# A change to a kernel

A Trainium2 kernel in Tile for eight cores. Each change is traced through the code before it is run; then its result is given, and at the end why.

## The inputs

From the reference program:

~~~python
kernel_name = 'mk_recurrent_d1_jaxref_r8_216fce'
_drawn_inputs = setup_float32
def setup_float32(seed: int=0):
    np.random.seed(seed)
    _w = jnp.asarray
    def _L0_attn_setup():
        import jax, jax.numpy as jnp
        import numpy as np
        B, T, C, H = (2, 256, 256, 16)
        HD = C // H
        BASE = 10000.0
        def _rope_tables(seq_len, d):
            p = jnp.arange(d // 2, dtype=jnp.float32)
            theta = jnp.power(BASE, -2.0 ** p / d)
            pos = jnp.arange(1, seq_len + 1, dtype=jnp.float32)[:, None]
            c = pos * theta
            ang = jnp.concatenate([c, c], axis=-1)
            return (jnp.cos(ang), jnp.sin(ang))
        def _rope(x):
            d = x.shape[-1]
            cos, sin = _rope_tables(x.shape[-2], d)
            half = d // 2
            x_rot = jnp.concatenate([-x[..., half:], x[..., :half]], axis=-1)
            return x * cos + x_rot * sin
        key = jax.random.key(0)
        k1, k2, k3 = jax.random.split(key, 3)
        x = jax.random.normal(k1, (B, T, C), dtype=jnp.float32)
        Wqkv = jax.random.normal(k2, (3 * C, C), dtype=jnp.float32) * 0.02
        bqkv = jnp.zeros((3 * C,), dtype=jnp.float32)
        Wo = jax.random.normal(k3, (C, C), dtype=jnp.float32) * 0.02
        bo = jnp.zeros((C,), dtype=jnp.float32)
        return {'x': x, 'Wqkv': Wqkv, 'bqkv': bqkv, 'Wo': Wo, 'bo': bo}
    _L0_attn_in = _L0_attn_setup()
    def _L0_ffn_setup():
        import math
        import jax, jax.numpy as jnp
        import numpy as np
        DIM = 256
        RANK = 8
        B, T = (4, 512)
        def _orthogonal(key, n):
            a = jax.random.normal(key, (n, n), dtype=jnp.float32)
            q, r = jnp.linalg.qr(a)
            q = q * jnp.sign(jnp.diagonal(r))[None, :]
            return q
        key = jax.random.key(0)
        kx, kf = jax.random.split(key)
        x = jax.random.normal(kx, (B, T, DIM), dtype=jnp.float32)
        fkeys = jax.random.split(kf, RANK)
        factors = jnp.stack([_orthogonal(fkeys[r], DIM) * (r + 1) ** (-0.5) for r in range(RANK)])
        bias = jnp.zeros((DIM,), dtype=jnp.float32)
        return {'x': x, 'factors': factors, 'bias': bias}
    _L0_ffn_in = _L0_ffn_setup()
    _d = {'L0_attn_x': _L0_attn_in['x'], 'L0_attn_Wqkv': _L0_attn_in['Wqkv'], 'L0_attn_bqkv': _L0_attn_in['bqkv'], 'L0_attn_Wo': _L0_attn_in['Wo'], 'L0_attn_bo': _L0_attn_in['bo'], 'L0_ffn_factors': _L0_ffn_in['factors'], 'L0_ffn_bias': _L0_ffn_in['bias']}
    _x0 = _d['L0_attn_x']
    _d['L0_attn_x'] = jax.random.normal(jax.random.fold_in(jax.random.key(0), 1), (4, 512, 256), dtype=_x0.dtype)
    del _x0
    return _d
def setup_float32(seed=0):
    import zlib
    import numpy as np
    out = dict(_drawn_inputs(seed))
    spreads = {'L0_attn_bqkv': (0.0, 0.754), 'L0_attn_bo': (0.0, 0.397), 'L0_ffn_bias': (0.0, 0.8)}
    factors = {'L0_attn_Wqkv': 8.0, 'L0_attn_Wo': 4.974}
    for name, (base, spread) in spreads.items():
        noise = np.random.default_rng([zlib.crc32(name.encode()), seed]).standard_normal(out[name].shape)
        drawn = base * np.exp(spread * noise) if base else spread * noise
        out[name] = jnp.asarray(drawn.astype(out[name].dtype))
    for name, factor in factors.items():
        out[name] = (out[name] * factor).astype(out[name].dtype)
    return out
def setup_inputs():
    return {k: jnp.asarray(v).astype(jnp.bfloat16) for k, v in setup_float32(0).items()}
~~~

## The kernel

This version passes the check below.

~~~python
import numpy as np
import ml_dtypes
import concourse.bass as bass
from concourse import mybir
from concourse.libnrt import PhysicalAddress, get_dma_mask_from_physical, logical_to_physical_core_id
F32 = mybir.dt.float32
BF = mybir.dt.bfloat16
F16 = mybir.dt.float16
AF = mybir.ActivationFunctionType
OP = mybir.AluOpType
AX = mybir.AxisListType
PSUM = bass.MemoryType.PSUM
POOL = mybir.EngineType.Pool
MROW = 22
def input_shard_spec():
    return {"L0_attn_x": (("core_a", "core_b"), None, None)}
def _consts():
    ident = np.eye(128)
    sel = np.zeros((128, 256))
    for h in range(8):
        base = (h // 4) * 128 + (h % 4) * 32
        for e in range(16):
            sel[h * 16 + e, base + e] = 1.0
        for d in range(8):
            sel[h * 16 + d + 8, base + 16 + d] = -1.0
            sel[h * 16 + d, base + 16 + d + 8] = 1.0
    for j in range(8):
        sel[:, 32 * j + MROW] = 0.0
    dup = np.zeros((128, 128))
    for a in range(128):
        for b in range(128):
            if a // 32 == b // 32 and a % 16 == b % 16 and a % 32 != MROW and b % 32 != MROW:
                dup[a, b] = 0.25
    neg = np.zeros((128, 4))
    neg[MROW::32, 2:] = -1.0
    p = np.arange(8, dtype=np.float32)
    theta = np.power(np.float32(10000.0), (-(np.float32(2.0) ** p) / np.float32(16))).astype(np.float32)
    pos = np.arange(1, 513, dtype=np.float32)[:, None]
    c = (pos * theta).astype(np.float32)
    ang = np.concatenate([c, c], axis=-1).astype(np.float64)
    tab = np.zeros((128, 512))
    for j in range(4):
        tab[32 * j:32 * j + 16] = np.cos(ang).T
        tab[32 * j + 16:32 * j + 32] = np.sin(ang).T
        tab[32 * j + MROW] = 1.0
    mains, tabs = [], []
    for par in range(2):
        row = np.concatenate([np.arange(par, 128, 2), np.arange(1 - par, 128, 2)])
        perm = np.zeros((128, 128))
        perm[row, np.arange(128)] = 1.0
        mask = np.where(row[None, :] > row[:, None], -1.0e30, 0.0)
        mains.append(np.concatenate([ident, sel, dup, mask, perm, neg], axis=1))
        tabs.append(tab.reshape(128, 4, 128)[:, :, row].reshape(128, 512))
    return np.stack(mains).astype(ml_dtypes.bfloat16), np.stack(tabs).astype(np.float16)
def _peer(arm, r):
    base = arm.logical - arm.logical % 8
    phys = logical_to_physical_core_id(base + r, arm.node_id_4)
    here = int(arm) % 128
    return (PhysicalAddress.from_phys(phys, node_id=arm.node_id_4), get_dma_mask_from_physical(here, phys),
            bin(get_dma_mask_from_physical(phys, here)).count("1"))
def kernel(tc, ins, outs):
    nc = tc.nc
    x = ins["L0_attn_x"]
    wqkv, bqkv = ins["L0_attn_Wqkv"], ins["L0_attn_bqkv"]
    wo, bo = ins["L0_attn_Wo"], ins["L0_attn_bo"]
    fac, fb = ins["L0_ffn_factors"], ins["L0_ffn_bias"]
    out = outs[0]
    main_np, tab_np = _consts()
    main_d = nc.inline_tensor(main_np, name="c_main")
    tab_d = nc.inline_tensor(tab_np, name="c_tab")
    hp_g = nc.gpsimd.partition_id() % 2
    hp_s = nc.sync.partition_id() % 2
    hp_a = nc.scalar.partition_id() % 2
    with tc.tile_pool(name="sb", bufs=1) as sb, \
            tc.tile_pool(name="p1", bufs=2, space=PSUM) as pp1, \
            tc.tile_pool(name="p2", bufs=3, space=PSUM) as pp2, \
            tc.tile_pool(name="pym", bufs=1, space=PSUM) as pym:
        xr = sb.tile([128, 4, 256], BF, name="xr")
        cm = sb.tile([128, 772], BF, name="cm")
        wr = sb.tile([128, 3, 256], BF, name="wr")
        bcol = sb.tile([128, 4], BF, name="bcol")
        tab = sb.tile([128, 512], F16, name="tab")
        fr = sb.tile([128, 2, 8, 256], BF, name="fr")
        wor = sb.tile([128, 2, 2, 128], BF, name="wor")
        fbr = sb.tile([128, 256], BF, name="fbr")
        bor = sb.tile([128, 256], BF, name="bor")
        xq = sb.tile([128, 2, 256], BF, name="xq")
        ident = cm[:, 0:128]
        sel = cm[:, 128:384]
        dup = cm[:, 384:512]
        mask = cm[:, 512:640]
        perm = cm[:, 640:768]
        neg = cm[:, 768:772]
        ones = sb.tile([128, 128], BF, name="ones")
        half = sb.tile([128, 128], BF, name="half")
        mxp = [sb.tile([128, 2, 128], BF, name=f"mxp{t}") for t in range(4)]
        vt = sb.tile([128, 4, 8, 17], BF, name="vt")
        maskw = sb.tile([128, 512], BF, name="maskw")
        eps = sb.tile([128, 1], F32, name="eps")
        gat = {t: sb.tile([128, 8, 256], BF, name=f"gat{t}") for t in (1, 2, 3, 0)}
        yr = {t: sb.tile([128, 64], BF, name=f"yr{t}") for t in (1, 2, 3, 0)}
        yt = {t: sb.tile([128, 2, 64], BF, name=f"yt{t}") for t in (1, 2, 3, 0)}
        nc.gpsimd.memset(vt[:, :, :, 16:17], 1.0)
        nc.gpsimd.memset(fbr[:], 0.0)
        nc.gpsimd.memset(bor[:], 0.0)
        nc.gpsimd.memset(ones[:], 1.0)
        nc.gpsimd.memset(half[:], 0.5)
        nc.gpsimd.memset(maskw[:, 0:384], 0.0)
        nc.gpsimd.dma_start(out=bcol[:, 3:4], in_=bqkv.rearrange("(s two p) -> p s two", two=2, p=128)[:, 2, bass.ds(1 - hp_g, 1)],
                            allow_slow_non_contiguous=True)
        for t2 in range(2):
            nc.gpsimd.dma_start(
                out=xq[64 * t2:64 * t2 + 64],
                in_=x.rearrange("one (tp t2 q hh) c -> t2 q (one tp) hh c", tp=2, t2=2, hh=2)[t2][:, :, bass.ds(hp_g, 1), :].rearrange("q a o c -> q a (o c)"))
        nc.gpsimd.dma_start(out=fbr[0:1, :], in_=fb[:].unsqueeze(0))
        nc.gpsimd.dma_start(out=bor[0:1, :], in_=bo[:].unsqueeze(0))
        for t in (1, 2, 3, 0):
            pr = slice(64 * (t % 2), 64 * (t % 2) + 64)
            nc.gpsimd.memset(gat[t][pr].bitcast(F32), 0.0)
        def wrow(s, cc):
            return wr[:, s, cc * 128:(cc + 1) * 128]
        wqk = sb.tile([128, 2, 2, 256], BF, name="wqk")
        wv = sb.tile([128, 2, 128], BF, name="wv")
        wot = sb.tile([128, 2, 256], BF, name="wot")
        bpos = sb.tile([128, 4], F32, name="bpos")
        xn = sb.tile([128, 4, 256], BF, name="xn")
        st = sb.tile([128, 4, 6], F32, name="st")
        mv = sb.tile([128, 4, 2], F32, name="mv")
        rs = sb.tile([128, 4], F32, name="rs")
        xnt = sb.tile([128, 2, 512], BF, name="xnt")
        xno = sb.tile([128, 2, 2, 128], BF, name="xno")
        qs = sb.tile([128, 2, 512], BF, name="qs")
        ks = sb.tile([128, 2, 512], BF, name="ks")
        qd = sb.tile([128, 2, 512], BF, name="qd")
        fsum = sb.tile([128, 2, 256], BF, name="fsum")
        th = sb.tile([128, 2, 256], F32, name="th")
        hh = sb.tile([128, 2, 256], F32, name="hh")
        g2t = sb.tile([128, 2, 256], F32, name="g2t")
        xg = sb.tile([128, 2, 256], F32, name="xg")
        cb = sb.tile([128, 256], F32, name="cb")
        junk = [sb.tile([128, 512], BF, name=f"junk{i}") for i in range(4)]
        zer = sb.tile([128, 512], BF, name="zer")
        ym = pym.tile([128, 512], F32, name="ym")
        qp2 = ym[:, 136:392]
        def fill(n_):
            for _ in range(n_):
                nc.tensor.matmul(ym[:], zer[:, 0:128], zer[:], start=True, stop=True)
        def stat(t):
            nc.vector.bn_stats(st[:, t], xr[:, t])
        def aggr(t):
            nc.vector.bn_aggr(mv[:, t], st[:, t])
        def rstd(hf):
            hs = slice(2 * hf, 2 * hf + 2)
            nc.scalar.activation(rs[:, hs], mv[:, hs, 1], AF.Sqrt, bias=eps[:])
            nc.vector.reciprocal(rs[:, hs], rs[:, hs])
        def norm(t):
            nc.vector.tensor_scalar(xn[:, t], xr[:, t], mv[:, t, 0:1], rs[:, t:t + 1], OP.subtract, OP.mult)
        def xtr(hf):
            xp = pp2.tile([128, 2, 256], F32, tag="s2", name="xp")
            for t in range(2):
                for cc in range(2):
                    nc.tensor.matmul(xp[:, cc, t * 128:(t + 1) * 128], xn[:, 2 * hf + t, cc * 128:(cc + 1) * 128], perm, start=True, stop=True)
            nc.scalar.copy(xnt[:, :, 256 * hf:256 * hf + 256], xp[:])
        def proj(s, hf):
            c = slice(256 * hf, 256 * hf + 256)
            if hf == 0:
                pj = pp1.tile([128, 2, 512], F32, tag="s1", name="pj")
                pjs = [pj[:, g, 0:256] for g in range(2)]
            else:
                pjs = [pp2.tile([128, 256], F32, tag="s2", name="pj")[:] for g in range(2)]
            for g in range(2):
                for cc in range(2):
                    nc.tensor.matmul(pjs[g], wqk[:, s, cc, g * 128:(g + 1) * 128], xnt[:, cc, c],
                                     start=(cc == 0), stop=(cc == 1))
            return pjs
        def rope(s, hf, pjs):
            c = slice(256 * hf, 256 * hf + 256)
            dst = (qs, ks)[s]
            for g in range(2):
                nc.vector.scalar_tensor_tensor(dst[:, g, c], pjs[g], bpos[:, 2 * s + g:2 * s + g + 1], tab[:, c], OP.add, OP.mult)
        def rope1(s, pjs):
            dst = (qs, ks)[s]
            for g in range(2):
                qf = sb.tile([128, 256], F32, name=f"qf{s}{g}")
                nc.scalar.activation(qf[:], pjs[g], AF.Identity, bias=bpos[:, 2 * s + g:2 * s + g + 1])
                nc.gpsimd.tensor_tensor(dst[:, g, 256:512], qf[:], tab[:, 256:512], OP.mult)
        def double(hf):
            c = slice(256 * hf, 256 * hf + 256)
            qdp = pp2.tile([128, 2, 256], F32, tag="s2", name="qdp")
            for g in range(2):
                nc.tensor.matmul(qdp[:, g], dup, qs[:, g, c], start=True, stop=True)
            nc.scalar.copy(qd[:, :, c], qdp[:])
        def vproj(hf):
            vps = pp2.tile([128, 2, 128], F32, tag="s2", name="vps")
            for kl in range(2):
                kb = 2 * hf + kl
                for cc in range(2):
                    nc.tensor.matmul(vps[:, kl], xnt[:, cc, kb * 128:(kb + 1) * 128], wv[:, cc], start=(cc == 0), stop=(cc == 1))
            nc.scalar.copy(vt[:, 2 * hf:2 * hf + 2, :, 0:16], vps[:].rearrange("p k (h d) -> p k h d", h=8))
        def fadd():
            fps = pp2.tile([128, 2, 256], F32, tag="s2", name="fps")
            for r in range(8):
                nc.tensor.matmul(fps[:], ident, fr[:, :, r, :], start=(r == 0), stop=(r == 7))
            return fps
        def gate0():
            for cc in range(2):
                nc.gpsimd.tensor_copy(xno[:, cc].rearrange("p tp (t2 q) -> p (tp t2) q", t2=2),
                                      xnt[:, cc].rearrange("p (t hh q) -> p t hh q", hh=2, q=64)[:, :, 0, :])
        def gate1():
            hps = pp2.tile([128, 2, 256], F32, tag="s2", name="hps")
            for tp in range(2):
                for cc in range(2):
                    nc.tensor.matmul(hps[:, tp], xno[:, cc, tp], fsum[:, cc], start=(cc == 0), stop=False)
                nc.tensor.matmul(hps[:, tp], ones[:], fbr[:], start=False, stop=True)
            nc.scalar.activation(th[:], hps[:], AF.Tanh, scale=0.5)
            nc.scalar.copy(hh[:], hps[:])
            nc.gpsimd.tensor_tensor(th[:], th[:], hh[:], OP.mult)
            nc.gpsimd.tensor_tensor(g2t[:], th[:], hh[:], OP.add)
        def wotr():
            wps = pp2.tile([128, 2, 256], BF, tag="s2", name="wps")
            for cc in range(2):
                for rb in range(2):
                    nc.tensor.transpose(wps[:, cc, rb * 128:(rb + 1) * 128], wor[:, rb, cc], ident)
            nc.scalar.mul(wot[:], wps[:], 0.5)
        def gate2():
            cps = pp2.tile([128, 256], F32, tag="s2", name="cps")
            for cc in range(2):
                nc.tensor.matmul(cps[:], bcol[:, 2 + cc:3 + cc].to_broadcast([128, 128]), wot[:, cc], start=(cc == 0), stop=False)
            nc.tensor.matmul(cps[:], half[:], bor[:], start=False, stop=True)
            nc.scalar.copy(cb[:], cps[:])
            nc.gpsimd.tensor_tensor(xg[:], g2t[:], cb[:].unsqueeze(1).to_broadcast([128, 2, 256]), OP.mult)
            nc.gpsimd.tensor_tensor(xg[:], xg[:], xq[:], OP.add)
        units = [(1, (0, 1)), (3, (0,)), (3, (1,)), (2, (0,)), (2, (1,)), (0, (0, 1))]
        n = len(units)
        pairs = [(i, p) for i in range(n) for p in range(2)]
        s1t, s2t, qd2, pts, ybs = {}, {}, {}, {}, {}
        ybase = {1: 0, 3: 376, 2: 0, 0: 376}
        def yvw(t):
            return ym[:, ybase[t]:ybase[t] + 136].rearrange("p (h d) -> p h d", h=8)
        def S1(m):
            i, p = pairs[m]
            t, gs = units[i]
            nk = 128 * (t + 1)
            ps = s1t[m] = pp1.tile([128, 2, 512], F32, tag="s1", name="s1")
            for gi, g in enumerate(gs):
                for j in (2 * p, 2 * p + 1):
                    r = slice(32 * j, 32 * j + 32)
                    nc.tensor.matmul(ps[:, j % 2, gi * nk:gi * nk + nk], qd[r, g, 128 * t:128 * t + 128], ks[r, g, 0:nk],
                                     start=(gi == 0), stop=True, skip_group_check=True)
        def M1(m):
            i, p = pairs[m]
            t, gs = units[i]
            if len(gs) == 2:
                for jl in range(2):
                    for gi in range(2):
                        c0 = 128 * (t + 1) * gi + 128 * t
                        nc.tensor.matmul(s1t[m][:, jl, c0:c0 + 128], ident, mask, start=False, stop=True, skip_group_check=True)
        def red(m):
            i, p = pairs[m]
            t, gs = units[i]
            nk = 128 * (t + 1)
            if len(gs) == 2:
                mo = mxp[t][:].rearrange("p g (j e) -> p j g e", e=32)[:, 2 * p:2 * p + 2, :, MROW]
                nc.vector.tensor_reduce(mo, s1t[m][:, :, 0:2 * nk].rearrange("p j (g k) -> p j g k", g=2), AX.X, OP.max)
            else:
                for j in (2 * p, 2 * p + 1):
                    nc.vector.tensor_tensor_reduce(junk[j][:, 0:nk], s1t[m][:, j % 2, 0:nk], maskw[:, 512 - nk:512], 1.0, -3.0e38,
                                                   OP.add, OP.max, mxp[t][:, gs[0], 32 * j + MROW:32 * j + MROW + 1])
        def qmax(i):
            t, gs = units[i]
            ng = len(gs)
            for gi, g in enumerate(gs):
                o_ = qp2[:, gi * 128:gi * 128 + 128]
                nc.tensor.matmul(o_, dup, qs[:, g, 128 * t:128 * t + 128], start=True, stop=False)
                nc.tensor.matmul(o_, mxp[t][:, g], ident, start=False, stop=True)
            qd2[i] = sb.tile([128, ng, 128], BF, name=f"qd2{i}")
            nc.scalar.copy(qd2[i][:].rearrange("p g q -> p (g q)"), qp2[:, 0:128 * ng])
            pts[i] = sb.tile([128, 4, ng, 128 * (t + 1)], BF, name=f"pt{i}")
        def S2(m):
            i, p = pairs[m]
            t, gs = units[i]
            nk = 128 * (t + 1)
            js = (2 * p, 2 * p + 1)
            for j in js:
                s2t[i, j] = pp2.tile([128, 512], F32, tag="s2", name="s2")
            for gi, g in enumerate(gs):
                for kb in range(t + 1):
                    for j in js:
                        r = slice(32 * j, 32 * j + 32)
                        c0 = gi * nk + 128 * kb
                        nc.tensor.matmul(s2t[i, j][:, c0:c0 + 128], ks[r, g, kb * 128:(kb + 1) * 128], qd2[i][r, gi, :],
                                         start=(gi == 0 and kb == 0), stop=True, skip_group_check=True)
        def M2(m):
            i, p = pairs[m]
            t, gs = units[i]
            nk = 128 * (t + 1)
            for j in (2 * p, 2 * p + 1):
                for gi in range(len(gs)):
                    c0 = gi * nk + 128 * t
                    nc.tensor.matmul(s2t[i, j][:, c0:c0 + 128], mask, ident, start=False, stop=True, skip_group_check=True)
                w = nk * len(gs)
                nc.scalar.activation(pts[i][:, j].rearrange("p g k -> p (g k)"), s2t[i, j][:, 0:w], AF.Exp)
        def pv(m):
            i, p = pairs[m]
            t, gs = units[i]
            for j in (2 * p, 2 * p + 1):
                for gi, g in enumerate(gs):
                    for kb in range(t + 1):
                        nc.tensor.matmul(yvw(t)[:, 4 * g + j, :], pts[i][:, j, gi, kb * 128:(kb + 1) * 128], vt[:, kb, 4 * g + j, :],
                                         start=(kb == 0), stop=(kb == t), skip_group_check=True)
        def fin1a(t):
            rl = sb.tile([128, 8], F32, name=f"rl{t}")
            nc.vector.reciprocal(rl[:], yvw(t)[:, :, 16])
            yb = ybs[t] = sb.tile([128, 8, 16], BF, name=f"yb{t}")
            nc.vector.tensor_tensor(yb[:], yvw(t)[:, :, 0:16], rl[:].unsqueeze(2).to_broadcast([128, 8, 16]), OP.mult)
        def fin1b(t):
            ytp = ym[:, 264:328].bitcast(BF)
            nc.tensor.transpose(ytp, ybs[t][:].rearrange("p h d -> p (h d)"), ident)
            nc.scalar.copy(yt[t][:].rearrange("p a b -> p (a b)"), ytp)
        def exch(k, cc_):
            for arm in tc.SwitchCoreId([POOL], n=128):
                me = arm.logical % 8
                to, dmask, n_in = _peer(arm, me ^ 1)
                cc_.remote_dma(yr[k][:], yt[k][:, 1, :], remote_sem=cc_.sems[k], pid=to.pnc, routing_id=to.rid, dma_engine_mask=dmask)
                cc_.wait_inc(cc_.sems[k], n_in, acquire=[yr[k][:]])
        spss, tmps = {}, {}
        def rows(k):
            return slice(64 * (k % 2), 64 * (k % 2) + 64)
        def fin2a(k):
            pr = rows(k)
            sps = spss[k] = pp2.tile([128, 256], F32, tag="s2", name="sps")
            nc.tensor.matmul(sps[pr], yt[k][:, 0, :], wot[:, 0], start=True, stop=False)
            nc.tensor.matmul(sps[pr], yr[k][:], wot[:, 1], start=False, stop=True)
        def fin2b(k):
            pr, tp = rows(k), k // 2
            tmp = sb.tile([128, 256], F32, name=f"tmp{k}")
            if k != 0:
                nc.scalar.copy(tmp[pr], spss[k][pr])
                nc.gpsimd.tensor_tensor(tmp[pr], tmp[pr], g2t[pr, tp], OP.mult)
                nc.gpsimd.tensor_tensor(gat[k][pr, 0, :], tmp[pr], xg[pr, tp], OP.add)
            else:
                nc.vector.tensor_tensor(tmp[pr], spss[k][pr], g2t[pr, tp], OP.mult)
                nc.vector.tensor_tensor(gat[k][pr, 0, :], tmp[pr], xg[pr, tp], OP.add)
        def gather(k, cc_):
            pr = rows(k)
            for arm in tc.SwitchCoreId([POOL], n=128):
                me = arm.logical % 8
                to, dmask, _ = _peer(arm, 0)
                if me == 0:
                    cc_.wait_inc(cc_.sems[4 + k], sum(_peer(arm, r)[2] for r in range(1, 8)), acquire=[gat[k][:]])
                else:
                    cc_.remote_dma(gat[k][pr, me, :], gat[k][pr, 0, :], remote_sem=cc_.sems[4 + k], pid=to.pnc, routing_id=to.rid,
                                   dma_engine_mask=dmask)
            ov = out.rearrange("b (t q hh) c -> t q b hh c", t=4, hh=2)
            nc.sync.dma_start(out=ov[k], in_=gat[k][pr].rearrange("p (b hh) c -> p b hh c", hh=2))
        ENG = mybir.EngineType
        with tc.collective(replica_groups=[list(range(8))], shared_outs=[gt[:] for gt in gat.values()] + [yy[:] for yy in yr.values()], sems=8) as cc_, \
                tc.manual_schedule(engines={ENG.PE, ENG.Activation, ENG.DVE}):
            xv = x.rearrange("one (t p) c -> p (one t) c", p=128)
            nc.sync.dma_start(out=xr[:, 0:2], in_=xv[:, 0:2])
            nc.sync.dma_start(out=xr[:, 2:4], in_=xv[:, 2:4])
            nc.scalar.preload_act_table(AF.Sqrt)
            nc.scalar.dma_start(out=cm[:], in_=main_d[bass.ds(hp_a, 1), :, :].rearrange("o p c -> p (o c)"))
            wv_ = wqkv.rearrange("(s two p) c -> p s two c", two=2, p=128)
            nc.sync.dma_start(out=wr[:], in_=wv_[:, :, bass.ds(hp_s, 1), :].rearrange("p s o c -> p s (o c)"))
            bv_ = bqkv.rearrange("(s two p) -> p s two", two=2, p=128)
            nc.scalar.dma_start(out=bcol[:, 0:3], in_=bv_[:, :, bass.ds(hp_a, 1)].rearrange("p s o -> p (s o)"), allow_slow_non_contiguous=True)
            nc.scalar.dma_start(out=tab[:], in_=tab_d[bass.ds(hp_a, 1), :, :].rearrange("o p c -> p (o c)"))
            fv = fac.rearrange("r (cc p) e -> p cc r e", p=128)
            for k in range(2):
                for cc in range(2):
                    nc.sync.dma_start(out=fr[:, cc, 4 * k:4 * k + 4], in_=fv[:, cc, 4 * k:4 * k + 4])
            for cc in range(2):
                wo_ = wo.rearrange("(r p) (two c) -> p r two c", p=128, two=2)[:, :, bass.ds(hp_s if cc == 0 else 1 - hp_s, 1), :]
                nc.sync.dma_start(out=wor[:, :, cc, :], in_=wo_.rearrange("p r o c -> p r (o c)"))
            nc.gpsimd.tensor_copy(maskw[:, 384:512], mask)
            nc.vector.memset(zer[:], 0.0)
            nc.vector.memset(eps[:], 1e-5)
            for t in (1, 2, 3, 0):
                nc.vector.memset(mxp[t][:], 0.0)
            fill(8)
            stat(0)
            stat(1)
            aggr(0)
            aggr(1)
            nc.scalar.activation(rs[:, 0:2], mv[:, 0:2, 1], AF.Sqrt, bias=eps[:])
            stat(2)
            nc.vector.reciprocal(rs[:, 0:2], rs[:, 0:2])
            norm(0)
            norm(1)
            xtr(0)
            fill(1)
            stat(3)
            aggr(2)
            aggr(3)
            nc.scalar.activation(rs[:, 2:4], mv[:, 2:4, 1], AF.Sqrt, bias=eps[:])
            pw = [pp2.tile([128, 2, 256], F32, tag="s2", name="pw") for _ in range(2)]
            for s in range(2):
                for cc in range(2):
                    nc.tensor.matmul(pw[s][:, cc], wrow(s, cc), sel, start=True, stop=True)
            nc.scalar.copy(wqk[:, 0], pw[0][:])
            nc.scalar.preload_act_table(AF.Exp)
            nc.vector.tensor_copy(wqk[:, 1], pw[1][:])
            bps = ym[:, 400:404]
            for s in range(2):
                for g in range(2):
                    nc.tensor.matmul(bps[:, 2 * s + g:2 * s + g + 1], sel[:, g * 128:(g + 1) * 128],
                                     bcol[:, s:s + 1], start=True, stop=True)
            nc.vector.reciprocal(rs[:, 2:4], rs[:, 2:4])
            norm(2)
            norm(3)
            nc.vector.tensor_tensor(bpos[:], bps, neg, OP.add)
            pj = proj(0, 0)
            rope(0, 0, pj)
            xtr(1)
            pj = proj(1, 0)
            rope(1, 0, pj)
            pvw = pp2.tile([128, 2, 128], BF, tag="s2", name="pvw")
            for cc in range(2):
                nc.tensor.transpose(pvw[:, cc], wrow(2, cc), ident)
            nc.scalar.copy(wv[:], pvw[:])
            double(0)
            S1(0)
            M1(0)
            red(0)
            pj = proj(0, 1)
            rope1(0, pj)
            S1(1)
            M1(1)
            red(1)
            pj = proj(1, 1)
            rope1(1, pj)
            gate0()
            vproj(0)
            vproj(1)
            double(1)
            fps = fadd()
            nc.scalar.mul(fsum[:], fps[:], float(1.0 / np.sqrt(8.0)))
            wotr()
            qmax(0)
            LA = 4
            for m in (2, 3):
                S1(m)
                M1(m)
                red(m)
            ends = {1: 1, 5: 3, 9: 2, 11: 0}
            for m in range(12):
                i, p = pairs[m]
                if p == 1 and i + 1 < n:
                    qmax(i + 1)
                if m + LA < 12:
                    S1(m + LA)
                S2(m)
                M2(m)
                if m + LA < 12:
                    M1(m + LA)
                if m > 0:
                    pv(m - 1)
                    if m - 1 in ends:
                        fin1a(ends[m - 1])
                if m + LA < 12:
                    red(m + LA)
                if m == 0:
                    gate1()
                if m == 1:
                    gate2()
                if m - 2 in ends:
                    fin1b(ends[m - 2])
                    exch(ends[m - 2], cc_)
                if m - 4 in ends:
                    k = ends[m - 4]
                    fin2a(k)
                    fin2b(k)
                    gather(k, cc_)
            pv(11)
            fin1a(0)
            fin2a(2)
            fin1b(0)
            exch(0, cc_)
            fin2b(2)
            gather(2, cc_)
            fin2a(0)
            fin2b(0)
            gather(0, cc_)
~~~

## The check

Each version is built for the chip and then run in the instruction-level simulator with its race detector on. The run must end, and the outputs must be finite and agree with the reference within bounds. A version can fail by a data race, a semaphore race, a deadlock, NaN or inf, wrong values, a read of memory that it has not written, or a refusal by the build. The simulator fills memory that was never written with NaN and refuses most reads of bytes that still belong to an earlier tile. Tile gives a tile its slot at its first write; tiles of one tag take their slots in the order in which the code first writes them, while other ready work may be reordered; a deadlock over slots is found when the kernel is built. The race detector takes semaphore waits and drains, with what follows from them, as order. Queue order serves between TensorE's matmuls and transposes, except in the row-tile case below; on another engine it does not order a compute instruction's write after an earlier compute instruction's read, whatever the distance. It also counts as data races, when nothing orders them, two engines on one PSUM bank and 32-partition quadrant, reads included; two matmuls from different row tiles of one tiling mode into one bank and quadrant; and two Pool instructions in which different Q7 cores both read or both write the same 16 partitions, the cores being counted from each operand's start partition. A wait on an engine's compute instruction covers its earlier compute instructions. Most reads of SBUF or PSUM bytes last written under another tensor's name are refused, padding included.

## Change 1, to the kernel above

~~~diff
--- before.py
+++ after.py
@@ -1,3 +1,4 @@
+import contextlib
 import numpy as np
 import ml_dtypes
 import concourse.bass as bass
@@ -95,28 +96,10 @@
         half = sb.tile([128, 128], BF, name="half")
         mxp = [sb.tile([128, 2, 128], BF, name=f"mxp{t}") for t in range(4)]
         vt = sb.tile([128, 4, 8, 17], BF, name="vt")
-        maskw = sb.tile([128, 512], BF, name="maskw")
         eps = sb.tile([128, 1], F32, name="eps")
         gat = {t: sb.tile([128, 8, 256], BF, name=f"gat{t}") for t in (1, 2, 3, 0)}
         yr = {t: sb.tile([128, 64], BF, name=f"yr{t}") for t in (1, 2, 3, 0)}
         yt = {t: sb.tile([128, 2, 64], BF, name=f"yt{t}") for t in (1, 2, 3, 0)}
-        nc.gpsimd.memset(vt[:, :, :, 16:17], 1.0)
-        nc.gpsimd.memset(fbr[:], 0.0)
-        nc.gpsimd.memset(bor[:], 0.0)
-        nc.gpsimd.memset(ones[:], 1.0)
-        nc.gpsimd.memset(half[:], 0.5)
-        nc.gpsimd.memset(maskw[:, 0:384], 0.0)
-        nc.gpsimd.dma_start(out=bcol[:, 3:4], in_=bqkv.rearrange("(s two p) -> p s two", two=2, p=128)[:, 2, bass.ds(1 - hp_g, 1)],
-                            allow_slow_non_contiguous=True)
-        for t2 in range(2):
-            nc.gpsimd.dma_start(
-                out=xq[64 * t2:64 * t2 + 64],
-                in_=x.rearrange("one (tp t2 q hh) c -> t2 q (one tp) hh c", tp=2, t2=2, hh=2)[t2][:, :, bass.ds(hp_g, 1), :].rearrange("q a o c -> q a (o c)"))
-        nc.gpsimd.dma_start(out=fbr[0:1, :], in_=fb[:].unsqueeze(0))
-        nc.gpsimd.dma_start(out=bor[0:1, :], in_=bo[:].unsqueeze(0))
-        for t in (1, 2, 3, 0):
-            pr = slice(64 * (t % 2), 64 * (t % 2) + 64)
-            nc.gpsimd.memset(gat[t][pr].bitcast(F32), 0.0)
         def wrow(s, cc):
             return wr[:, s, cc * 128:(cc + 1) * 128]
         wqk = sb.tile([128, 2, 2, 256], BF, name="wqk")
@@ -138,13 +121,14 @@
         g2t = sb.tile([128, 2, 256], F32, name="g2t")
         xg = sb.tile([128, 2, 256], F32, name="xg")
         cb = sb.tile([128, 256], F32, name="cb")
-        junk = [sb.tile([128, 512], BF, name=f"junk{i}") for i in range(4)]
         zer = sb.tile([128, 512], BF, name="zer")
         ym = pym.tile([128, 512], F32, name="ym")
         qp2 = ym[:, 136:392]
         def fill(n_):
             for _ in range(n_):
                 nc.tensor.matmul(ym[:], zer[:, 0:128], zer[:], start=True, stop=True)
+        def fillq():
+            nc.tensor.matmul(ym[:, 136:376], zer[:, 0:128], zer[:, 0:240], start=True, stop=True, skip_group_check=True)
         def stat(t):
             nc.vector.bn_stats(st[:, t], xr[:, t])
         def aggr(t):
@@ -165,9 +149,9 @@
             c = slice(256 * hf, 256 * hf + 256)
             if hf == 0:
                 pj = pp1.tile([128, 2, 512], F32, tag="s1", name="pj")
-                pjs = [pj[:, g, 0:256] for g in range(2)]
             else:
-                pjs = [pp2.tile([128, 256], F32, tag="s2", name="pj")[:] for g in range(2)]
+                pj = pp2.tile([128, 2, 256], F32, tag="s2", name="pj")
+            pjs = [pj[:, g, 0:256] for g in range(2)]
             for g in range(2):
                 for cc in range(2):
                     nc.tensor.matmul(pjs[g], wqk[:, s, cc, g * 128:(g + 1) * 128], xnt[:, cc, c],
@@ -189,7 +173,7 @@
             qdp = pp2.tile([128, 2, 256], F32, tag="s2", name="qdp")
             for g in range(2):
                 nc.tensor.matmul(qdp[:, g], dup, qs[:, g, c], start=True, stop=True)
-            nc.scalar.copy(qd[:, :, c], qdp[:])
+                nc.scalar.copy(qd[:, g, c], qdp[:, g])
         def vproj(hf):
             vps = pp2.tile([128, 2, 128], F32, tag="s2", name="vps")
             for kl in range(2):
@@ -197,11 +181,9 @@
                 for cc in range(2):
                     nc.tensor.matmul(vps[:, kl], xnt[:, cc, kb * 128:(kb + 1) * 128], wv[:, cc], start=(cc == 0), stop=(cc == 1))
             nc.scalar.copy(vt[:, 2 * hf:2 * hf + 2, :, 0:16], vps[:].rearrange("p k (h d) -> p k h d", h=8))
-        def fadd():
-            fps = pp2.tile([128, 2, 256], F32, tag="s2", name="fps")
-            for r in range(8):
+        def fadd(fps, k):
+            for r in range(4 * k, 4 * k + 4):
                 nc.tensor.matmul(fps[:], ident, fr[:, :, r, :], start=(r == 0), stop=(r == 7))
-            return fps
         def gate0():
             for cc in range(2):
                 nc.gpsimd.tensor_copy(xno[:, cc].rearrange("p tp (t2 q) -> p (tp t2) q", t2=2),
@@ -250,22 +232,16 @@
         def M1(m):
             i, p = pairs[m]
             t, gs = units[i]
-            if len(gs) == 2:
-                for jl in range(2):
-                    for gi in range(2):
-                        c0 = 128 * (t + 1) * gi + 128 * t
-                        nc.tensor.matmul(s1t[m][:, jl, c0:c0 + 128], ident, mask, start=False, stop=True, skip_group_check=True)
+            for jl in range(2):
+                for gi in range(len(gs)):
+                    c0 = 128 * (t + 1) * gi + 128 * t
+                    nc.tensor.matmul(s1t[m][:, jl, c0:c0 + 128], ident, mask, start=False, stop=True, skip_group_check=True)
         def red(m):
             i, p = pairs[m]
             t, gs = units[i]
-            nk = 128 * (t + 1)
-            if len(gs) == 2:
-                mo = mxp[t][:].rearrange("p g (j e) -> p j g e", e=32)[:, 2 * p:2 * p + 2, :, MROW]
-                nc.vector.tensor_reduce(mo, s1t[m][:, :, 0:2 * nk].rearrange("p j (g k) -> p j g k", g=2), AX.X, OP.max)
-            else:
-                for j in (2 * p, 2 * p + 1):
-                    nc.vector.tensor_tensor_reduce(junk[j][:, 0:nk], s1t[m][:, j % 2, 0:nk], maskw[:, 512 - nk:512], 1.0, -3.0e38,
-                                                   OP.add, OP.max, mxp[t][:, gs[0], 32 * j + MROW:32 * j + MROW + 1])
+            nk, ng = 128 * (t + 1), len(gs)
+            mo = mxp[t][:, gs[0]:gs[0] + ng].rearrange("p g (j e) -> p j g e", e=32)[:, 2 * p:2 * p + 2, :, MROW]
+            nc.vector.tensor_reduce(mo, s1t[m][:, :, 0:ng * nk].rearrange("p j (g k) -> p j g k", g=ng), AX.X, OP.max)
         def qmax(i):
             t, gs = units[i]
             ng = len(gs)
@@ -354,8 +330,9 @@
             ov = out.rearrange("b (t q hh) c -> t q b hh c", t=4, hh=2)
             nc.sync.dma_start(out=ov[k], in_=gat[k][pr].rearrange("p (b hh) c -> p b hh c", hh=2))
         ENG = mybir.EngineType
-        with tc.collective(replica_groups=[list(range(8))], shared_outs=[gt[:] for gt in gat.values()] + [yy[:] for yy in yr.values()], sems=8) as cc_, \
-                tc.manual_schedule(engines={ENG.PE, ENG.Activation, ENG.DVE}):
+        es = contextlib.ExitStack()
+        with es:
+            es.enter_context(tc.manual_schedule(engines={ENG.PE, ENG.Activation, ENG.DVE, ENG.Pool}))
             xv = x.rearrange("one (t p) c -> p (one t) c", p=128)
             nc.sync.dma_start(out=xr[:, 0:2], in_=xv[:, 0:2])
             nc.sync.dma_start(out=xr[:, 2:4], in_=xv[:, 2:4])
@@ -373,70 +350,87 @@
             for cc in range(2):
                 wo_ = wo.rearrange("(r p) (two c) -> p r two c", p=128, two=2)[:, :, bass.ds(hp_s if cc == 0 else 1 - hp_s, 1), :]
                 nc.sync.dma_start(out=wor[:, :, cc, :], in_=wo_.rearrange("p r o c -> p r (o c)"))
-            nc.gpsimd.tensor_copy(maskw[:, 384:512], mask)
             nc.vector.memset(zer[:], 0.0)
             nc.vector.memset(eps[:], 1e-5)
-            for t in (1, 2, 3, 0):
+            for t in (1, 3, 2, 0):
                 nc.vector.memset(mxp[t][:], 0.0)
+            gz = {t: gat[t][64 * (t % 2):64 * (t % 2) + 64].bitcast(F32) for t in gat}
+            nc.vector.memset(gz[1], 0.0)
+            for t in (0, 2):
+                nc.scalar.copy(gz[t].rearrange("p a b -> p (a b)").rearrange("p (r n) -> p r n", r=4),
+                               zer[64 * (t % 2):64 * (t % 2) + 64].bitcast(F32).unsqueeze(1).to_broadcast([64, 4, 256]))
+            nc.gpsimd.memset(vt[:, :, :, 16:17], 1.0)
+            nc.gpsimd.memset(fbr[:], 0.0)
+            nc.gpsimd.memset(bor[:], 0.0)
+            nc.gpsimd.memset(ones[:], 1.0)
+            nc.gpsimd.memset(half[:], 0.5)
+            nc.gpsimd.memset(gz[3], 0.0)
+            cc_ = es.enter_context(tc.collective(
+                replica_groups=[list(range(8))],
+                shared_outs=[gt[:] for gt in gat.values()] + [yy[:] for yy in yr.values()], sems=8))
             fill(8)
             stat(0)
             stat(1)
             aggr(0)
             aggr(1)
-            nc.scalar.activation(rs[:, 0:2], mv[:, 0:2, 1], AF.Sqrt, bias=eps[:])
-            stat(2)
-            nc.vector.reciprocal(rs[:, 0:2], rs[:, 0:2])
+            rstd(0)
             norm(0)
             norm(1)
             xtr(0)
-            fill(1)
+            stat(2)
             stat(3)
             aggr(2)
             aggr(3)
-            nc.scalar.activation(rs[:, 2:4], mv[:, 2:4, 1], AF.Sqrt, bias=eps[:])
-            pw = [pp2.tile([128, 2, 256], F32, tag="s2", name="pw") for _ in range(2)]
-            for s in range(2):
-                for cc in range(2):
-                    nc.tensor.matmul(pw[s][:, cc], wrow(s, cc), sel, start=True, stop=True)
-            nc.scalar.copy(wqk[:, 0], pw[0][:])
-            nc.scalar.preload_act_table(AF.Exp)
-            nc.vector.tensor_copy(wqk[:, 1], pw[1][:])
+            rstd(1)
+            nc.gpsimd.dma_start(out=bcol[:, 3:4], in_=bqkv.rearrange("(s two p) -> p s two", two=2, p=128)[:, 2, bass.ds(1 - hp_g, 1)],
+                                allow_slow_non_contiguous=True)
+            for t2 in range(2):
+                nc.gpsimd.dma_start(
+                    out=xq[64 * t2:64 * t2 + 64],
+                    in_=x.rearrange("one (tp t2 q hh) c -> t2 q (one tp) hh c", tp=2, t2=2, hh=2)[t2][:, :, bass.ds(hp_g, 1), :].rearrange("q a o c -> q a (o c)"))
+            nc.gpsimd.dma_start(out=fbr[0:1, :], in_=fb[:].unsqueeze(0))
+            nc.gpsimd.dma_start(out=bor[0:1, :], in_=bo[:].unsqueeze(0))
+            norm(2)
+            norm(3)
             bps = ym[:, 400:404]
             for s in range(2):
+                pw = pp2.tile([128, 2, 256], F32, tag="s2", name="pw")
+                for cc in range(2):
+                    nc.tensor.matmul(pw[:, cc], wrow(s, cc), sel, start=True, stop=True)
+                nc.scalar.copy(wqk[:, s], pw[:])
                 for g in range(2):
                     nc.tensor.matmul(bps[:, 2 * s + g:2 * s + g + 1], sel[:, g * 128:(g + 1) * 128],
                                      bcol[:, s:s + 1], start=True, stop=True)
-            nc.vector.reciprocal(rs[:, 2:4], rs[:, 2:4])
-            norm(2)
-            norm(3)
             nc.vector.tensor_tensor(bpos[:], bps, neg, OP.add)
             pj = proj(0, 0)
             rope(0, 0, pj)
             xtr(1)
             pj = proj(1, 0)
+            double(0)
             rope(1, 0, pj)
+            pj = proj(0, 1)
+            rope1(0, pj)
+            S1(0)
+            M1(0)
+            red(0)
+            pj = proj(1, 1)
+            rope1(1, pj)
+            nc.scalar.preload_act_table(AF.Exp)
+            S1(1)
+            M1(1)
+            red(1)
             pvw = pp2.tile([128, 2, 128], BF, tag="s2", name="pvw")
             for cc in range(2):
                 nc.tensor.transpose(pvw[:, cc], wrow(2, cc), ident)
             nc.scalar.copy(wv[:], pvw[:])
-            double(0)
-            S1(0)
-            M1(0)
-            red(0)
-            pj = proj(0, 1)
-            rope1(0, pj)
-            S1(1)
-            M1(1)
-            red(1)
-            pj = proj(1, 1)
-            rope1(1, pj)
             gate0()
+            fps = pp2.tile([128, 2, 256], F32, tag="s2", name="fps")
+            fadd(fps, 0)
             vproj(0)
+            double(1)
+            fadd(fps, 1)
+            nc.scalar.mul(fsum[:], fps[:], float(1.0 / np.sqrt(8.0)))
             vproj(1)
-            double(1)
-            fps = fadd()
-            nc.scalar.mul(fsum[:], fps[:], float(1.0 / np.sqrt(8.0)))
-            wotr()
             qmax(0)
             LA = 4
             for m in (2, 3):
@@ -463,7 +457,10 @@
                 if m == 0:
                     gate1()
                 if m == 1:
+                    wotr()
+                if m == 2:
                     gate2()
+                fillq()
                 if m - 2 in ends:
                     fin1b(ends[m - 2])
                     exch(ends[m - 2], cc_)
~~~

### Trace

1. Hunks in order.
   - `contextlib` is imported. `maskw`, the early Pool memsets and DMAs, the four Pool `gat` memsets and `junk` are removed.
   - `fillq` is added: a zero matmul into `ym[:, 136:376]`.
   - `proj` with hf=1 now takes one s2 tile `[128,2,256]` instead of two.
   - `double` copies `qdp` per g. `fadd` is split into halves with `fps` passed in.
   - `M1` masks every unit, and `red` uses `tensor_reduce` for every unit.
   - `manual_schedule` is entered first and now includes Pool; the collective is entered later, inside it.
   - `gat` is zeroed by DVE (1), ACT (0, 2) and Pool (3).
   - The preamble is reordered; `wotr` moves to m=1 and `gate2` to m=2.

2. Do removed names survive? `maskw` was used only by its memset, the mask copy and the old `red`. `junk` was used only in the old `red`. Both uses are gone.

3. Does the new `M1` mask the right block? For unit (3,(0,)), nk=512 and c0=384, so columns 384:512 of bank `jl` get `ident.T @ mask`, which is mask[q,k]. `S1` with gi=0 used `start=True` over 0:512, so those written-bits are set and the matmul adds. For t=2, nk=384, c0=256. For two groups, t=1 gives c0=128 and 384, and t=0 gives c0=0 and 128, as before. The old path added `maskw[:, 512-nk:512]`, zeros and then the same mask, so the sums match. Each row tile j%2 keeps its own bank, and the masking matmul uses the full array, so no two row tiles share a bank.

4. `red` shapes. For ng=1, g=1 and p=1: `mxp[t][:, 1:2]` becomes [128,4,1,32], sliced to [128,2,1] at column MROW. The input `s1t[:, :, 0:nk]` becomes [128,2,1,nk], reduced over X to [128,2,1]. `mxp` was zeroed by DVE earlier. Other columns stay 0, so `qmax` reads only written data.

5. Does `fillq` destroy live data in `ym`? `yvw` occupies 0:136 or 376:512; `fillq` writes 136:376, so the data miss each other. The Trainium skill on PSUM says a first matmul clears the whole bank's written-bits. Is a group open then? `pv` runs kb=0..t for one head to its stop before the next head, and `qmax` closes each gi pair in two matmuls. Every group is closed when `fillq` is issued, so the cleared bits cost nothing. What about 136:376 itself? At m=1, `qmax(1)` writes 136:264 and ACT copies it to `qd2[1]` before `fillq` in code order; `ym` is one tile, so the write waits for the copy. `fin1b` writes `ym[:, 264:328]` after that iteration's `fillq`, and its ACT copy precedes the next one. At m=11 the same order holds, and `fin1b(0)` comes after the loop. Nothing live is overwritten.

6. PE against DVE or ACT in that bank: `fin1a` at m=2 reads `yvw(1)` on DVE, then `fillq` writes the bank. Both accesses name the tile `ym`, and Tile orders same-bank accesses of two engines within a tensor. The same tracking puts `double`'s g=1 matmul after the g=0 copy out of the `qdp` bank.

7. `proj` with hf=1: group g=0 stops at cc=1 before g=1 starts. The second start clears bits, not data, so g=0's finished 256 columns survive. `pj` is 2 KiB, one bank.

8. Can the three s2 slots deadlock? The first-write order is xp, pw, pw, xp, qdp, pj, pj, pvw, fps, vps, qdp, vps, then the `S2` tiles. The longest-held tile is `fps`: written by `fadd(fps, 0)`, then vps and qdp use the other two slots, each read by the next ACT copy. `fadd(fps, 1)` and the `fsum` copy follow, then the second vps. No ACT instruction ahead of those copies needs a later PE one. In the loop, `S2(0)` takes two slots and `M2` exps read them; `gate1` takes one. `wotr` and `gate2` each take one with an immediate reader. After the loop only `fin2a(2)` holds sps across `fin1b(0)`, which uses `ym` and no s2 slot.

9. The s1 slots: pj(0,0), pj(1,0), S1(0), S1(1). `rope(0,0)` and `rope(1,0)` release the first two on DVE, both before `red(0)`. `double(0)` sits before `rope(1,0)` and needs only `qs` from `rope(0,0)`. No cycle forms.

10. Does fixed Pool order hang across cores? The order is memsets, collective entry, DMAs, rope1 products, `gate0`, `gate1`, `gate2`, then `exch(1)` at m=3 and `gather(1)` at m=5. Each `exch` sends before it waits, and the peer does likewise. Core 0's wait in `gather(1)` needs only sends that others reach after `exch(1)`, which core 0 has already served. `exch(0)` precedes `fin2b(2)` on every core, so no core waits on a later step of another.

11. `gat` zeroing. `gz[0]` is [64,8,128] fp32, 1024 per partition, regrouped as [64,4,256]; `zer[0:64]` as fp32 is [64,256], broadcast to that shape. `zer` is written by DVE first. `gat[1]` and `gat[3]` cover rows 64:128, `gat[0]` and `gat[2]` rows 0:64, matching `rows(k)`. All four precede the collective that names them in `shared_outs`, so the entry follows the zeroing.

12. Pool neighbours: the memset of `half` spans 128 partitions, then `gz[3]` starts at 64, so core 4 and core 0 both write partitions 64-79 with no data dependency. Is that a counted race? The old code had the same kind of neighbourhood: full memsets of `half` and `maskw`, then `gat[1]` at 64. Its printed waits, for the `fbr` and `bor` DMAs, concern memsets earlier than `half`. Whether Tile adds a wait for this pair is not printed, and the Trainium skill requires one only for a read of another core's write. The bytes are disjoint, so data are intact; this stays the residual doubt.

13. Moved consumers. `gate2` at m=2 reads `wot` from `wotr` at m=1, and `fin2a(1)` at m=5 reads it later. `bcol[:, 3:4]`, `xq` and row 0 of `fbr` and `bor` are loaded before `gate1` and `gate2` in code order, after their memsets. `S1(2)` needs `qd[384:512]`, written by `double(1)` before it. `preload_act_table(AF.Exp)` follows both Sqrt calls.

14. Weighing: values, shapes, slots and cross-core waits all close. The riskiest new access is `fillq` into the bank that holds the `pv` results, closed by the column range `136:376` and by groups complete at each issue. What remains is the Pool memset pair of step 12 and the changed nesting of the collective, neither shown to fail. The forecast is a pass.

Verdict before the run: it passes the check (chance of passing: 68 in 100).

### Result

The version passed the check.

## Why change 1 passed

A near version was refused by the build:

~~~text
AssertionError: tensor_scalar on nc.gpsimd: op0=add and op1=pow must each be one of bypass, add, subtract, mult, max, min, is_equal, is_gt, is_ge, is_le, is_lt, the Pool engine's TENSOR_SCALAR op set (neuron-cc: NCC_IXCG966 "Instruction engine check failed (Pool)"; a bit-vector op pair is a Vector-engine-only form there, NCC_IBIR766). not_equal and the bit-vector ops run on nc.vector.tensor_scalar; divide, pow, mod and abs_max on neither engine's tensor_scalar
~~~

From that version to this one:

~~~diff
--- before.py
+++ after.py
@@ -97,4 +97,5 @@
         mxp = [sb.tile([128, 2, 128], BF, name=f"mxp{t}") for t in range(4)]
         vt = sb.tile([128, 4, 8, 17], BF, name="vt")
+        eps = sb.tile([128, 1], F32, name="eps")
         gat = {t: sb.tile([128, 8, 256], BF, name=f"gat{t}") for t in (1, 2, 3, 0)}
         yr = {t: sb.tile([128, 64], BF, name=f"yr{t}") for t in (1, 2, 3, 0)}
@@ -135,5 +136,6 @@
         def rstd(hf):
             hs = slice(2 * hf, 2 * hf + 2)
-            nc.gpsimd.tensor_scalar(rs[:, hs], mv[:, hs, 1], 1e-5, -0.5, OP.add, OP.pow)
+            nc.scalar.activation(rs[:, hs], mv[:, hs, 1], AF.Sqrt, bias=eps[:])
+            nc.vector.reciprocal(rs[:, hs], rs[:, hs])
         def norm(t):
             nc.vector.tensor_scalar(xn[:, t], xr[:, t], mv[:, t, 0:1], rs[:, t:t + 1], OP.subtract, OP.mult)
@@ -335,5 +337,5 @@
             nc.sync.dma_start(out=xr[:, 0:2], in_=xv[:, 0:2])
             nc.sync.dma_start(out=xr[:, 2:4], in_=xv[:, 2:4])
-            nc.scalar.preload_act_table(AF.Exp)
+            nc.scalar.preload_act_table(AF.Sqrt)
             nc.scalar.dma_start(out=cm[:], in_=main_d[bass.ds(hp_a, 1), :, :].rearrange("o p c -> p (o c)"))
             wv_ = wqkv.rearrange("(s two p) c -> p s two c", two=2, p=128)
@@ -350,4 +352,5 @@
                 nc.sync.dma_start(out=wor[:, :, cc, :], in_=wo_.rearrange("p r o c -> p r (o c)"))
             nc.vector.memset(zer[:], 0.0)
+            nc.vector.memset(eps[:], 1e-5)
             for t in (1, 3, 2, 0):
                 nc.vector.memset(mxp[t][:], 0.0)
@@ -413,4 +416,5 @@
             pj = proj(1, 1)
             rope1(1, pj)
+            nc.scalar.preload_act_table(AF.Exp)
             S1(1)
             M1(1)
~~~

The place most easily broken, by the near version's evidence, is `rstd`. The refusal names `tensor_scalar on nc.gpsimd` with `op0=add and op1=pow`; only the removed line `nc.gpsimd.tensor_scalar(rs[:, hs], mv[:, hs, 1], 1e-5, -0.5, OP.add, OP.pow)` matches. The passing version keeps `nc.scalar.activation(rs[:, hs], mv[:, hs, 1], AF.Sqrt, bias=eps[:])` and `nc.vector.reciprocal`, so Pool gets no `pow`. The deciding rule comes from the message: Pool's op set for `tensor_scalar` lacks `pow`, and Vector's lacks it too.

The Sqrt form comes with companions: `nc.vector.memset(eps[:], 1e-5)` precedes `rstd(0)`, and `preload_act_table(AF.Exp)` follows `rstd(1)` and precedes the first `AF.Exp`.

The other risk is `fillq` in the bank of the `pv` results. It writes `ym[:, 136:376]`; the results lie in 0:136 and 376:512, and each accumulation group is closed when it is issued. Across cores, `wait_inc` without `block_collective=True` only declares a count, so fixing Pool's order does not hold Pool there.

The trace in hindsight. The forecast was right, but no step tested the operators of `rstd`; step 13 only says that `preload_act_table(AF.Exp)` "follows both Sqrt calls". Steps 5 and 6 close the `fillq` risk.

Step 10 is false where it takes `wait_inc` for a wait in Pool order ("sends before it waits", "Core 0's wait in `gather(1)`"): `wait_inc` there executes nothing and holds no engine; later accesses of `yr[k]` or `gat[k]` wait. Its conclusion stands.

Step 8's order of first writes is the one in the code: both hf=1 projections precede `pvw`.

Step 12 left open whether there is a wait that is not printed; the result settles that doubt for the checker, not for a chip.

To carry over. When a change moves work to Pool or rewrites a reciprocal square root, check each `tensor_scalar` operator against that engine's op set, and that the Sqrt form's `eps` is written before it is read.
